# A change to a kernel

A Trainium2 kernel in raw Bass. Each change is traced through the code before it is run; then its result is given, and at the end why.

## The inputs

From the reference program:

~~~python
kernel_name = 'mk_prb_d1_jaxref_r8_1df775'
_drawn_inputs = setup_inputs
def setup_inputs(seed: int=0):
    np.random.seed(seed)
    _w = jnp.asarray
    def _L0_attn_setup():
        import jax, jax.numpy as jnp
        import numpy as np
        B, T, D, H = (4, 256, 128, 16)
        HD = D // H
        EPS = 1e-05
        NEG = 10000000000.0
        key = jax.random.key(seed)
        k1, k2, k3 = jax.random.split(key, 3)
        return {'target': jax.random.normal(k1, (B, T, D), dtype=jnp.float32), 'w_qkv': jax.random.normal(k2, (D, 3 * D), dtype=jnp.float32) * 0.02, 'w_proj': jax.random.normal(k3, (D, D), dtype=jnp.float32) * (0.02 / np.sqrt(24.0)), 'b_proj': jnp.zeros((D,), dtype=jnp.float32), 'ln_gamma': jnp.ones((D,), dtype=jnp.float32), 'ln_beta': jnp.zeros((D,), dtype=jnp.float32)}
    _L0_attn_in = _L0_attn_setup()
    def _L0_ffn_setup():
        import jax, jax.numpy as jnp
        import numpy as np
        E, D, MULT, K = (8, 128, 4, 2)
        B, S = (4, 256)
        H = MULT * D
        key = jax.random.key(seed)
        k0, k1, k2, k3 = jax.random.split(key, 4)
        x = jax.random.normal(k0, (B, S, D), dtype=jnp.float32)
        Wr = jax.random.normal(k1, (E, D), dtype=jnp.float32) * D ** (-0.5)
        W1 = jax.random.normal(k2, (E, D, H), dtype=jnp.float32) * D ** (-0.5)
        b1 = jnp.zeros((E, H), dtype=jnp.float32)
        W2 = jax.random.normal(k3, (E, H, D), dtype=jnp.float32) * H ** (-0.5)
        b2 = jnp.zeros((E, D), dtype=jnp.float32)
        return {'x': x, 'Wr': Wr, 'W1': W1, 'b1': b1, 'W2': W2, 'b2': b2}
    _L0_ffn_in = _L0_ffn_setup()
    _d = {'L0_attn_target': _L0_attn_in['target'], 'L0_attn_w_qkv': _L0_attn_in['w_qkv'], 'L0_attn_w_proj': _L0_attn_in['w_proj'], 'L0_attn_b_proj': _L0_attn_in['b_proj'], 'L0_attn_ln_gamma': _L0_attn_in['ln_gamma'], 'L0_attn_ln_beta': _L0_attn_in['ln_beta'], 'L0_ffn_Wr': _L0_ffn_in['Wr'], 'L0_ffn_W1': _L0_ffn_in['W1'], 'L0_ffn_b1': _L0_ffn_in['b1'], 'L0_ffn_W2': _L0_ffn_in['W2'], 'L0_ffn_b2': _L0_ffn_in['b2']}
    _x0 = _d['L0_attn_target']
    _d['L0_attn_target'] = jax.random.normal(jax.random.fold_in(jax.random.key(seed), 1), (32, 256, 128), dtype=_x0.dtype)
    del _x0
    return _d
def setup_inputs(seed=0):
    import zlib
    import numpy as np
    out = dict(_drawn_inputs(seed))
    spreads = {'L0_attn_b_proj': (0.0, 0.1),
     'L0_attn_ln_gamma': (1.0, 0.2),
     'L0_attn_ln_beta': (0.0, 0.1),
     'L0_ffn_b1': (0.0, 0.544),
     'L0_ffn_b2': (0.0, 0.371)}
    factors = {'L0_attn_w_qkv': 8.0, 'L0_attn_w_proj': 8.0}
    for name, (base, spread) in spreads.items():
        noise = np.random.default_rng([zlib.crc32(name.encode()), seed]).standard_normal(out[name].shape)
        drawn = base * np.exp(spread * noise) if base else spread * noise
        out[name] = jnp.asarray(drawn.astype(out[name].dtype))
    for name, factor in factors.items():
        out[name] = (out[name] * factor).astype(out[name].dtype)
    return out
~~~

## The kernel

This version passes the check below. Parts that the changes do not touch are left out, as marked.

~~~python
from contextlib import ExitStack
import concourse.bass as bass
from concourse import mybir
F32 = mybir.dt.float32
F16 = mybir.dt.float16
BF16 = mybir.dt.bfloat16
I32 = mybir.dt.int32
U32 = mybir.dt.uint32
ALU = mybir.AluOpType
ACT = mybir.ActivationFunctionType
AX = mybir.AxisListType
P = 128
def attention_and_moe(nc, x, w_qkv, w_proj, b_proj, gamma, beta, w_router, w1, b1, w2, b2, out):
    B, T, D = x.shape
    E, _, HID = w1.shape
    H = 16
    HD = D // H
    QT = T // P
    NT = B * QT
    HC = HID // P
    G, J = 4, 4
    ROWS = P // J
    SHIFT_ROW = 3
    LN_EPS = 1e-5
    SCALE = 1.0 / HD ** 0.5
    SHIFT_UNIT = 64.0
    MASKED = 32768.0
    S = 2 * P
    NS = B * T * 2 // S + E
    SW = D + 5
    NOWHERE = float(1 << 29)
    CHUNKS = 4
    TC = NT // CHUNKS
    assert D == P and QT == 2 and HD == 8 and G * J == H and ROWS == 4 * HD
    ctx = ExitStack()
    with ctx:
        def sb(name, shape, dt=F32):
            return ctx.enter_context(nc.sbuf_tensor(name, shape, dt))
        def sem(name):
            return ctx.enter_context(nc.semaphore(name))
        qk_rows = nc.dram_tensor("qk_rows", [2, 2, P, 4, T], F16).ap()
        parts_dram = nc.dram_tensor("parts_dram", [2 * B * T + NS * S, D], F32).ap()
        x_slots = nc.dram_tensor("x_slots", [NS * S, SW], F32).ap()
# ... lines 44 to 84 left out
        mv2 = sb("mv2", [P, QT, 2])
        rstd2 = sb("rstd2", [P, QT])
        y2 = sb("y2", [P, QT, D])
        PIECES = E
# ... lines 89 to 109 left out
        BITS = (E - 1).bit_length()
        UNROLL = 8
        FIELDS = UNROLL + 2
        RUNS = NS // UNROLL + 1
        assert NS % UNROLL == 0 and FIELDS * BITS < 31
        padded_experts = sb("padded_experts", [P, UNROLL * RUNS + 2])
        packed = sb("packed", [P, 2, RUNS])
# ... lines 117 to 133 left out
        Y_BUFS, DEST_BUFS = 4, 8
# ... lines 135 to 138 left out
        LAST_CHUNKS, PART_BUFS = 8, 4
        LC = NT // LAST_CHUNKS
        parts = xn_rows[:, :, :].rearrange("p t d -> p (t d)")[:, 0:NT * D].rearrange("p (b t d) -> p b t d", b=PART_BUFS, d=2 * D)
        wide = [ctx.enter_context(nc.psum_tensor(f"wide{i}", [P, 1024], F32)) for i in range(2)]
        logits = wide[0][:, 0:NT * E].rearrange("p (t e) -> p t e", e=E)
        bank = {n: ctx.enter_context(nc.psum_tensor(f"bank_{n}", [P, 512], F32)) for n in ("maxA", "maxB", "head", "misc")}
# ... lines 145 to 178 left out
        mv2_ready = sem("mv2_ready")
        rstd2_ready = sem("rstd2_ready")
        y2_ready = sem("y2_ready")
        y2_scaled = sem("y2_scaled")
# ... lines 183 to 212 left out
        PROJECT, MAXIMA, SOFT, FINISH, LAST = range(5)
        SEND = FINISH
        STAGES = 5
        USES = [
            ("maxA", "m0", MAXIMA), ("maxB", "m1", MAXIMA),
            ("misc", "qk", PROJECT),
            ("head", "o1", FINISH), ("maxA", "m2", MAXIMA), ("maxB", "m3", MAXIMA),
            ("misc", "v", MAXIMA), ("maxA", "m4", MAXIMA), ("wide0", "s0", SOFT),
            ("maxB", "m5", MAXIMA), ("wide1", "s1", SOFT), ("misc", "oT0", FINISH),
            ("maxA", "m6", MAXIMA), ("maxB", "m7", MAXIMA), ("wide0", "s2", SOFT),
            ("misc", "oT1", FINISH), ("maxA", "m8", MAXIMA), ("maxB", "m9", MAXIMA),
            ("head", "onT", FINISH), ("wide1", "s3", SOFT), ("maxA", "m10", MAXIMA),
            ("wide0", "s4", SOFT), ("maxB", "m11", MAXIMA), ("misc", "proj", FINISH), ("wide1", "s5", SOFT),
            ("head", "o0", SOFT), ("misc", "shift", MAXIMA),
        ]
        LAST_AFTER, SUM_AFTER, SEND_AFTER = "m11", "s0", ("m0", "m0")
        TAIL = 24
        assert (TAIL - STAGES + 1) % 2 == 0
        SCORES = [(0, (0,)), (0, (1,)), (1, (0, 1)), (0, (2,)), (0, (3,)), (1, (2, 3))]
        def has(s, stage):
            return 0 <= s - stage < B if isinstance(s, int) else True
        def use(s, what):
            name = next(n for n, w, _ in USES if w == what)
            mine = [(w, h) for n, w, h in USES if n == name]
            at = [w for w, h in mine if has(s, h)].index(what)
            per_stage = [(h, sum(x == h for _, x in mine)) for h in range(STAGES)]
            if isinstance(s, int):
                return name, at + sum(n * min(max(s - h, 0), B) for h, n in per_stage)
            return name, s * len(mine) + (at - sum(n * h for h, n in per_stage))
        def buf(name):
            return wide[int(name[-1])] if name.startswith("wide") else bank[name]
        def room(eng, s, what):
            name, before = use(s, what)
            if not isinstance(before, int) or before > 0:
                eng.wait_ge(emptied[name], before)
            return buf(name), filled[name]
        def full(eng, s, what):
            name, before = use(s, what)
            eng.wait_ge(filled[name], before + 1)
            return buf(name), emptied[name]
        def made(eng, s, what):
            name, before = use(s, what)
            eng.wait_ge(emptied[name], before + 1)
        def later(eng, sem_, count, when):
            if when:
                eng.wait_ge(sem_, count)
        def beyond(s, n):
            return s > n if isinstance(s, int) else True
        def steps(eng, step, after=((), ()), first_tile=None, written_out=False, in_loop=STAGES - 1):
            experts = None
            first_whole = in_loop if not written_out else TAIL
            count = TAIL - first_whole
            for s in range(1, first_whole):
                step(s, s % 2)
                for other in after[s] if s < len(after) else ():
                    other()
            if count:
                with eng.Fori(0, count // 2) as i:
                    for k in range(2):
                        step(i * 2 + (first_whole + k), k)
            for s in range(first_whole + count, B + STAGES - 1):
                if s == B + 2 and first_tile:
                    experts = first_tile()
                step(s, s % 2)
            return experts
        def experts_of(eng, i):
            return eng.value_load(packed_i[0:1, 0, bass.ds(i, 1)], min_val=0, max_val=(1 << FIELDS * BITS) - 1)
        def expert_of(experts, k, back):
            return (experts >> BITS * (k + 2 - back)) & (E - 1)
        def tiles(eng, step, load=True, experts=None, begun=0):
            for s in range(begun, UNROLL):
                step(s, s, experts)
            with eng.Fori(0, NS // UNROLL - 1) as i:
                experts = experts_of(eng, i + 1) if load else None
                for k in range(UNROLL):
                    step(i * UNROLL + (UNROLL + k), k, experts)
            experts = experts_of(eng, NS // UNROLL) if load else None
            step(NS, 0, experts)
            step(NS + 1, 1, experts)
        def first(s):
            return s < NS if isinstance(s, int) else True
        def hides(s):
            return 1 <= s <= NS if isinstance(s, int) else True
        def pieces(s):
            if not isinstance(s, int):
                return ()
            return [i for i in range(PIECES) if s == TAIL + i + (i == PIECES - 1)]
        def sends(s, what):
            if s < TAIL:
                places = SEND_AFTER
                begin = 2 * (s - SEND)
            else:
                places = ("m0", "m0", "m0") if (s - TAIL) % 2 == 0 else SEND_AFTER
                begin = 2 * (TAIL - SEND) + (5 * (s - TAIL) + 1) // 2
            return [t for u, t in enumerate(range(begin, begin + len(places))) if places[u] == what and 0 <= t < NT]
        def part_of(i, low):
            w, at = 2 * (2 * i // PIECES) + low, 2 * HID * (i % (PIECES // 2))
            return w_parts[:, w, at:at + 2 * HID]
        def second(s):
            return s >= 2 if isinstance(s, int) else True
        GROUPS = NT // 4
        ACT_GROUPS = 13
        ROUTER_SCALE = 64.0
        BETA_PARTS = 8
        ROUTE_PICKED = 11
        EXPERTS_PACKED = 16
        ROUTE_DONE = 27
        ROUTE_WEIGHTS = 31
        MOMENTS = [(0, 8), (8, 16), (16, 24), (24, 40), (40, 56), (56, 64)]
        assert NT == 64
        EARLY_AFTER = 4
        TRANSPOSED = ("maxA", "maxB", "head")
        def transposed(g):
            return bank[TRANSPOSED[g % 3]]
        def part_of_group(g, w):
            return xnT16[:, 2 * g:2 * g + 2, w, :]
        def wait_normed(eng, g):
            if g < ACT_GROUPS:
                eng.wait_ge(normed_act, g + 1)
            else:
                eng.wait_ge(normed_dve, g - ACT_GROUPS + 1)
        block = ctx.enter_context(nc.Block())
        @block.sync
        def _(sp):
# ... lines 337 to 340 left out
            def load_piece(i):
                w = w1[2 * i:2 * i + 2].rearrange("e p h -> p e h") if i < PIECES // 2 else \
                    w2[2 * i - PIECES:2 * i + 2 - PIECES].rearrange("e (c p) d -> p (e c) d", p=P)
                sp.dma_start(piece[i % 2].rearrange("p (a b) -> p a b", b=w.shape[2]), w).then_inc(piece_loaded[i % 2], 16)
            def fill_slots(begin, end):
                xs = x_slots.rearrange("(c p r) d -> c p (r d)", c=16, p=P)
                for c in range(begin, end):
                    sp.dma_start(xs[c, :, :], fill[:, :, :].rearrange("p r d -> p (r d)")).then_inc(slots_filled, 16)
            def load_experts():
                with nc.allow_non_contiguous_dma(reason="biases by hidden unit, once"):
                    sp.dma_start(b1_all[:, :, :], b1.rearrange("e (c p) -> p e c", p=P)).then_inc(expert_weights, 16)
                sp.dma_start(b2_twice[:, :, :], b2.rearrange("(o e) d -> o e d", o=1).to_broadcast([2, E, D])).then_inc(expert_weights, 16)
                for i in range(2):
                    load_piece(i)
            def load_half(b, par, h):
                gs = slice(2 * h, 2 * h + 2)
                qr = qk_rows[par, 0, :, :, :].rearrange("(g j d) t q -> j (d t) g q", g=G, j=J)
                kr = qk_rows[par, 1, :, :, :].rearrange("(g jd) t q -> (jd t) g q", g=G)
                for j in range(J):
                    rows = slice(ROWS * j, ROWS * (j + 1))
                    sp.dma_start(q_diag[rows, par, gs, j, :], qr[j, :, gs, :]).then_inc(half_loaded[h], 16)
                sp.dma_start(k_cat[:, par, gs, :], kr[:, gs, :]).then_inc(half_loaded[h], 16)
            def step(s, par):
                for i in pieces(s):
                    if 1 <= i < PIECES - 1:
                        sp.wait_ge(piece_low, i)
                        load_piece(i + 1)
                if has(s, PROJECT):
                    made(sp, s, "qk")
                    sp.nop(nofuse=True)
                    sp.wait_ge(qk_high_ready, s + 1)
                    sp.nop(nofuse=True)
                    sp.dma_start(qk_rows[par, :, :, :, :].rearrange("c p t q -> p c (t q)"),
                                 split[:, :, :].rearrange("p (c t) q -> p c (t q)", c=2)).then_inc(rows_stored, 16)
                    if has(s, SOFT):
                        name, before = use(s, "s2")
                        sp.wait_ge(filled[name], before + 1)
                    sp.wait_ge(rows_stored, s * 16 + 16)
                    sp.nop(nofuse=True)
                    load_half(s, par, 0)
                    if has(s, SOFT):
                        name, before = use(s, "s5")
                        sp.wait_ge(filled[name], before + 1)
                        sp.nop(nofuse=True)
                    load_half(s, par, 1)
                if has(s, MAXIMA):
                    b = s - MAXIMA
                    made(sp, s, "shift")
                    sp.nop(nofuse=True)
                    for j in range(J):
                        row = ROWS * j + SHIFT_ROW
# ... lines 392 to 403 left out
            def tile(s, k, experts):
                quad = k % 4
                if not first(s):
                    return
                later(sp, xg_used, s * 2 - 6, beyond(s, 3))
                sp.nop(nofuse=True)
                sp.dma_start(xg[:, quad, :, :], x_slots[bass.ds(s * S, S), :].rearrange("(t p) d -> p t d", p=P)).then_inc(xg_loaded[quad], 16)
            tiles(sp, tile, load=False)
# ... lines 412 to 416 left out
                    sp.wait_ge(out_ready, c - PART_BUFS + 1)
                sp.dma_start(parts[:, c % PART_BUFS, :, :], both[:, LC * c:LC * (c + 1), :]).then_inc(parts_loaded[c % PART_BUFS], 16)
        @block.gpsimd
        def _(pool):
            pool.memset(head_edge[:, :], 0.0).then_inc(consts, 1)
            pool.memset(eps[:, :], LN_EPS).then_inc(consts, 1)
            pool.memset(padded_experts[:, :], 0.0).then_inc(consts, 1)
            pool.memset(split[:, :, :], 0.0).then_inc(consts, 1)
            pool.memset(ident[:, :], 0.0).then_inc(consts, 1)
            pool.memset(ident16[:, :], 0.0).then_inc(consts, 1)
            pool.memset(mask16[:, :], 0.0).then_inc(consts, 1)
            pool.memset(half[:, :], -0.5).then_inc(consts, 1)
            pool.memset(ones[:, :], 1.0).then_inc(consts, 1)
            pool.memset(ones16[:, :], 1.0).then_inc(consts, 1)
            pool.memset(one_rows[:, :], 1.0).then_inc(consts, 1)
            pool.memset(after16[:, :], 0.0).then_inc(consts, 1)
            pool.wait_ge(consts, 12)
            pool.affine_select(out=head_edge[:, :], in_=head_edge[:, :], compare_op=ALU.not_equal, fill=1.0, base=0,
                               pattern=[[-HD, H]], channel_multiplier=1).then_inc(consts, 1)
            pool.affine_select(out=ident[:, :], in_=ident[:, :], compare_op=ALU.not_equal, fill=1.0, base=0,
                               pattern=[[-1, P]], channel_multiplier=1).then_inc(consts, 1)
            pool.affine_select(out=ident16[:, :], in_=ident16[:, :], compare_op=ALU.not_equal, fill=MASKED, base=0,
                               pattern=[[-1, P]], channel_multiplier=1).then_inc(consts, 1)
            pool.affine_select(out=mask16[:, :], in_=mask16[:, :], compare_op=ALU.is_ge, fill=-MASKED, base=0,
                               pattern=[[-1, P]], channel_multiplier=1).then_inc(consts, 1)
            pool.affine_select(out=after16[:, :], in_=after16[:, :], compare_op=ALU.is_gt, fill=-1.0, base=0,
                               pattern=[[1, P]], channel_multiplier=-1).then_inc(consts, 1)
            pool.iota(order[:, :], pattern=[[-1, E]], base=E, channel_multiplier=0,
                      allow_small_or_imprecise_dtypes=True).then_inc(consts, 1)
            pool.iota(tile_start[:, :], pattern=[[S, NS]], base=0, channel_multiplier=0,
                      allow_small_or_imprecise_dtypes=True).then_inc(consts, 1)
            pool.iota(xn_rows[:, :, D + 1], pattern=[[2 * P, NT]], base=0, channel_multiplier=2,
                      allow_small_or_imprecise_dtypes=True).then_inc(consts, 1)
            pool.memset(xn_rows[:, :, D + 3], 1.0).then_inc(consts, 1)
            pool.iota(minus_row[:, :], pattern=[[0, 1]], base=0, channel_multiplier=-1,
                      allow_small_or_imprecise_dtypes=True).then_inc(consts, 1)
            pool.iota(spare_row[:, :], pattern=[[P, NS * 2]], base=2 * B * T, channel_multiplier=1,
                      allow_small_or_imprecise_dtypes=True).then_inc(consts, 1)
            pool.memset(fill[:, :, :], 0.0).then_inc(consts, 1)
            pool.wait_ge(consts, 24)
            pool.memset(fill[:, :, D + 1], NOWHERE).then_inc(fill_ready, 1)
            for c, (begin, end) in enumerate(MOMENTS):
                if c < 2:
                    pool.memset(q_diag[:, 0, 2 * c:2 * c + 2, :, :], 0.0).then_inc(consts, 1)
                pool.wait_ge(var_ready, c + 1)
                pool.tensor_tensor(rstd[:, begin:end], var[:, begin:end], half[:, 0:end - begin], ALU.pow).then_inc(rstd_ready, 1)
                if c == 1:
                    pool.wait_ge(w_high, 1)
                    pool.tensor_tensor(w16[:, 1, :], wqkv[:, :], w16[:, 0, :], ALU.subtract).then_inc(w_low, 1)
                elif c == 2:
                    pool.memset(q_diag[:, 1, :, :, :], 0.0).then_inc(consts, 1)
                elif c == 3:
                    pool.memset(v_aug[:, :, :, :, :], 0.0).then_inc(consts, 1)
                    pool.wait_ge(consts, 28)
                    pool.memset(v_aug[:, :, :, :, HD:HD + 1], 1.0).then_inc(consts, 1)
            pool.memset(goes_on[:, :, :], 1.0).then_inc(consts, 1)
            pool.wait_ge(consts, 30)
            pool.memset(goes_on[:, :, 0], 0.0).then_inc(consts, 1)
            def add_beta(begin, count):
                mine = x_all[:, begin:begin + count, :]
                pool.tensor_tensor(mine, mine, beta_bc[:, :].rearrange("p (o d) -> p o d", o=1).to_broadcast([P, count, D]),
                                   ALU.add).then_inc(res_ready if begin + count == NT // 2 else offset_ready, 1)
            wait_normed(pool, ACT_GROUPS - 1)
            wait_normed(pool, GROUPS - 1)
            pool.wait_ge(weights_loaded, 64)
            pool.wait_ge(route, ROUTE_PICKED + 1)
            for c in range(BETA_PARTS // 2):
                add_beta(NT // BETA_PARTS * c, NT // BETA_PARTS)
            def send_tile(t):
                for c in range(2):
                    pool.indirect_dma_start(out=x_slots, out_offset=bass.IndirectOffsetOnAxis(ap=slot_i[:, t, c:c + 1], axis=0),
                                            in_=xn_rows[:, t, :], in_offset=None).then_inc(sent[t % 2], 16)
            def mask(s, u):
                made(pool, s, f"s{u}")
                pool.nop(nofuse=True)
                n, width = (J, T) if SCORES[u][0] == 0 else (2 * J, P)
                part = probs[:, u, :].rearrange("p (j q) -> p j q", q=width)[:, :, 0:P]
                pool.affine_select(out=part, in_=part, compare_op=ALU.is_ge, fill=0.0, base=0,
                                   pattern=[[0, n], [1, P]], channel_multiplier=-1).then_inc(probs_ready, 1)
            def add_normed(b):
                pool.wait_ge(y2_scaled, b * QT + QT)
                mine = x_all[:, b * QT:(b + 1) * QT, :]
                pool.tensor_tensor(mine, mine, y2[:, :, :], ALU.add).then_inc(res_ready, 1)
            def powers(s):
                b = s - LAST
                pool.wait_ge(mv2_ready, b * 3 + 3)
                pool.tensor_tensor(rstd2[:, :], mv2[:, :, 1], half[:, 0:QT], ALU.pow).then_inc(rstd2_ready, 1)
            def sums(s):
                b = s - FINISH
                if has(s - 1, FINISH):
                    made(pool, s - 1, "proj")
                pool.tensor_tensor(xpb[:, :, :], xn_all[:, bass.ds(b * QT, QT), :],
                                   bproj_bc[:, :].rearrange("p (o d) -> p o d", o=1).to_broadcast([P, QT, D]), ALU.add).then_inc(xpb_ready, 1)
            def step(s, par):
                if isinstance(s, int) and s == SEND:
                    pool.wait_ge(slots_filled, 256)
                    pool.wait_ge(route, ROUTE_WEIGHTS)
                for _, what, stage_ in USES:
                    if what[0] == "s" and what != "shift" and has(s, SOFT):
                        mask(s, int(what[1:]))
                    for t in sends(s, what):
                        send_tile(t)
                    if what == "m0" and 5 <= s < 5 + B // 2:
                        add_beta(QT * (B // 2 + s - 5), QT)
                    if what == SUM_AFTER and has(s - 1, LAST):
                        add_normed(s - 1 - LAST)
                    if what == SUM_AFTER and has(s, LAST):
                        powers(s)
                    if what == SUM_AFTER and has(s, FINISH):
                        sums(s)
                if s == B + LAST - 1:
                    add_normed(s - LAST)
            steps(pool, step, written_out=True)
            def tile(s, k, experts):
                if second(s):
                    of = (k - 2) % DEST_BUFS
                    pool.wait_ge(y_ready, s * 2 - 2)
                    pool.nop(nofuse=True)
                    for t in range(2):
                        pool.indirect_dma_start(out=parts_dram, out_offset=bass.IndirectOffsetOnAxis(ap=dest[:, of, t:t + 1].bitcast(U32), axis=0),
                                                in_=y[:, of % Y_BUFS, t, :], in_offset=None).then_inc(placed[of], 16)
            tiles(pool, tile, load=False)
        @block.scalar
        def _(act):
            act.dma_start(wr[:, :], w_router).then_inc(router_loaded, 16)
            act.dma_start(wqkv[:, :], w_qkv).then_inc(qkv_loaded, 16)
            act.dma_start(wp[:, :], w_proj).then_inc(weights_loaded, 16)
            act.dma_start(bproj_bc[:, :], b_proj.rearrange("(o d) -> o d", o=1).to_broadcast([P, D])).then_inc(weights_loaded, 16)
            act.dma_start(gamma_bc[:, :], gamma.rearrange("(o d) -> o d", o=1).to_broadcast([P, D])).then_inc(weights_loaded, 16)
            act.dma_start(beta_bc[:, :], beta.rearrange("(o d) -> o d", o=1).to_broadcast([P, D])).then_inc(weights_loaded, 16)
            act.wait_ge(qkv_loaded, 16)
            act.activation(w16[:, 0, :], wqkv[:, :], ACT.Copy).then_inc(w_high, 1)
            act.wait_ge(wrT_filled, 1)
            act.activation(wr16[:, 0, :], bank["head"][:, 0:E], ACT.Copy, scale=ROUTER_SCALE).then_inc(wr_high, 1)
            def high_group(g):
                act.wait_ge(xnT_filled, g + 1)
                act.activation(part_of_group(g, 0), transposed(g)[:, :].rearrange("p (b q) -> p b q", b=2), ACT.Copy).then_inc(x_high, 1)
            def exp_of_logits():
                act.wait_ge(less_top, 2)
                act.activation(prob[:, :, :], prob[:, :, :], ACT.Exp, scale=1.0 / ROUTER_SCALE).then_inc(exp_router, 1)
                act.activation(top[:, 1, :], top[:, 1, :], ACT.Exp, scale=1.0 / ROUTER_SCALE).then_inc(exp_router, 1)
            def copy(s, what, dst, cols, rows=P, scale=1.0):
                ps, empty = full(act, s, what)
                act.activation(dst, ps[0:rows, 0:cols], ACT.Copy, scale=scale).then_inc(empty, 1)
            def exp(s, u):
                ps, empty = full(act, s, f"s{u}")
                act.activation(probs[:, u, :], ps[:, :], ACT.Exp, scale=SCALE).then_inc(empty, 1)
            def high_piece(i):
                act.wait_ge(piece_loaded[i % 2], 16 * (i // 2 + 1))
                act.activation(part_of(i, 0), piece[i % 2], ACT.Copy).then_inc(piece_high, 1)
            def step(s, par):
                for _, what, stage_ in USES:
                    if not has(s, stage_):
                        pass
                    elif what == "qk":
                        ps, _ = full(act, s, what)
                        later(act, rows_stored, s * 16, beyond(s, 0))
                        act.activation(split[:, 0:5:4, :], ps[:, :].rearrange("p (c q) -> p c q", c=2), ACT.Copy).then_inc(qk_hi_ready, 1)
                    elif what == "v":
                        ps, empty = full(act, s, what)
                        act.activation(v_aug[:, 1 - par, :, :, 0:HD],
                                       ps[:, 0:QT * D].rearrange("p (t h d) -> p t h d", t=QT, h=H), ACT.Copy).then_inc(empty, 1)
                        for i in pieces(s):
                            high_piece(i)
                    elif what in ("o0", "o1"):
                        ps, empty = full(act, s, what)
                        half_ = int(what[1:])
                        act.activation(o_T[:, 2 * half_:2 * half_ + 2, :], ps[:, :], ACT.Copy).then_inc(empty, 1)
                    elif what == "onT":
                        copy(s, what, o_nT[:, :], T)
                    elif what == "shift":
                        copy(s, what, shift_T[:, :], T, rows=H, scale=1.0 / SHIFT_UNIT)
                    elif what[0] == "s":
                        exp(s, int(what[1:]))
                if has(s, LAST):
                    b = s - LAST
                    act.wait_ge(rstd2_ready, b * 1 + 1)
                    act.wait_ge(y2_ready, b * QT + (QT + 1))
                    for t in range(QT):
                        act.activation(y2[:, t, :], y2[:, t, :], ACT.Copy, scale=rstd2[:, t:t + 1]).then_inc(y2_scaled, 1)
            def hidden(s, par, e, half_):
                act.wait_ge(h_filled, s * 2 + (half_ + 1))
                for c in range(HC // 2 * half_, HC // 2 * (half_ + 1)):
                    act.activation(hT[:, par, c, :], wide[par][:, S * c:S * (c + 1)], ACT.Gelu,
                                   bias=b1_all[:, bass.ds(e, 1), c:c + 1].rearrange("p a b -> p (a b)")).then_inc(h_ready, 1)
            def high_hidden(s, par, half_):
                cs = slice(HC // 2 * half_, HC // 2 * (half_ + 1))
                act.wait_ge(h_ready, s * HC + HC // 2 * (half_ + 1))
                act.activation(hT_parts[:, par, 0, cs, :], hT[:, par, cs, :], ACT.Copy).then_inc(h_high, 1)
            def tile(s, k, experts):
                quad = k % 4
                par = quad % 2
                if hides(s):
                    hidden(s - 1, 1 - par, expert_of(experts, k, 1), 0)
                if first(s):
                    act.wait_ge(xg_T_filled, s + 1)
                    act.activation(xgT[:, par, 0, :], bank[("maxA", "misc")[par]][:, 0:S], ACT.Copy).then_inc(xg_T_high, 1)
                if hides(s):
                    high_hidden(s - 1, 1 - par, 0)
                    hidden(s - 1, 1 - par, expert_of(experts, k, 1), 1)
                if second(s):
                    of = (k - 2) % DEST_BUFS
                    before = (k - 2 - Y_BUFS) % DEST_BUFS
                    later(act, placed[before], (s - k) * 4 + (32 if k >= 2 + Y_BUFS else 0), beyond(s, 1 + Y_BUFS))
                    act.wait_ge(xg_used, s * 2 - 2)
                    act.wait_ge(y_filled, s - 1)
                    for t in range(2):
                        act.activation(y[:, of % Y_BUFS, t, :], bank[("head", "maxB")[par]][:, D * t:D * (t + 1)], ACT.Copy,
                                       scale=chosen[:, of, t, 0:1]).then_inc(y_ready, 1)
            def first_tile():
                act.wait_ge(expert_weights, 32)
                act.wait_ge(packing, EXPERTS_PACKED)
                experts = experts_of(act, 0)
                tile(0, 0, experts)
                return experts
# ... lines 632 to 651 left out
        def _(dve):
            V = nc.vector
# ... lines 654 to 658 left out
            def normalise_group(g):
                for t in range(4 * g, 4 * g + 4):
                    ins = V.tensor_scalar(xn_all[:, t, :], x_all[:, t, :], mean[:, t:t + 1], rstd[:, t:t + 1], ALU.subtract, ALU.mult)
                ins.then_inc(normed_dve, 1)
            def low_group(g):
                dve.wait_ge(x_high, g + 1)
                V.tensor_tensor(part_of_group(g, 1), transposed(g)[:, :].rearrange("p (b q) -> p b q", b=2), part_of_group(g, 0),
                                ALU.subtract).then_inc(x_low, 1)
            def low_router():
                dve.wait_ge(wr_high, 1)
                V.scalar_tensor_tensor(out=wr16[:, 1, :], in0=bank["head"][:, 0:E], scalar=ROUTER_SCALE, in1=wr16[:, 0, :],
                                       op0=ALU.mult, op1=ALU.subtract).then_inc(wr_low, 1)
            def tiles_moments(begin, end):
                for t in range(begin, end):
                    if t % 8 == 0:
                        dve.wait_ge(x_loaded[t // 8], 16)
                    V.bn_stats(stats[:, t, :], x_all[:, t, :]).then_inc(prep, 1)
# ... lines 676 to 695 left out
            def offsets(c):
                cols = slice(*MOMENTS[c])
                dve.wait_ge(rstd_ready, c + 1)
                V.scalar_tensor_tensor(out=offset[:, cols], in0=mean[:, cols], scalar=-0.5, in1=rstd[:, cols],
                                       op0=ALU.mult, op1=ALU.mult).then_inc(moments_ready, 1)
            route_count = 0
            def then(ins):
                nonlocal route_count
                route_count += 1
                ins.then_inc(route, 1)
                dve.wait_ge(route, route_count)
            def over_experts(a):
                return a.rearrange("p (t o) -> p t o", o=1).to_broadcast([P, NT, E])
            def over_tiles(a, n_):
                return a.rearrange("p (o e) -> p o e", o=1).to_broadcast([P, n_, E])
# ... lines 711 to 727 left out
                nonlocal route_count
                V.tensor_tensor(prob[:, :, :], logits[:, :, :], over_experts(top[:, 0, :]), ALU.subtract).then_inc(less_top, 1)
                V.tensor_tensor(top[:, 1, :], top[:, 1, :], top[:, 0, :], ALU.subtract).then_inc(less_top, 1)
                dve.wait_ge(route_counts, 1)
                total = wide[1][:, 512:1024]
                then(V.tensor_reduce(padded[:, :], total.rearrange("p (e t) -> p e t", e=E), axis=AX.X, op=ALU.add))
                then(V.tensor_scalar(padded_i[:, :], padded[:, :], float(S - 1), None, ALU.add))
                then(V.tensor_scalar(padded_i[:, :], padded_i[:, :], S.bit_length() - 1, None, ALU.logical_shift_right))
                then(V.tensor_scalar(padded[:, :], padded_i[:, :], float(S), None, ALU.mult))
                then(V.tensor_tensor_scan(ends[:, :], ones[:, 0:E], padded[:, :], 0.0, ALU.mult, ALU.add))
                then(V.tensor_tensor(padded[:, :], ends[:, :], padded[:, :], ALU.subtract))
                first_tile_total = total.rearrange("p (e t) -> p e t", e=E)[:, :, 0]
                then(V.tensor_tensor(first_tile_total, first_tile_total, padded[:, :], ALU.add))
                dve.wait_ge(consts, 31)
                then(V.tensor_tensor_scan(place_by_expert[:, :, :].rearrange("p e t -> p (e t)"), goes_on[:, :, :].rearrange("p e t -> p (e t)"), total, 0.0,
                                          ALU.mult, ALU.add))
                then(V.tensor_tensor(rank[:, :, :], wide[1][:, 0:512].rearrange("p (t e) -> p t e", e=E),
                                     place_by_expert[:, :, :].rearrange("p e t -> p t e"), ALU.add))
                for c in range(2):
                    V.tensor_tensor((others, place)[c][:, :, :], pick16[:, c, :, :], rank[:, :, :], ALU.mult).then_inc(route, 1)
                    route_count += 1
                for c in range(2):
                    dve.wait_ge(route, route_count - 1)
                    V.tensor_reduce(slot[:, c, :], (others, place)[c][:, :, :], axis=AX.X, op=ALU.add).then_inc(route, 1)
                    route_count += 1
                for c in range(2):
                    dve.wait_ge(route, route_count - 1)
                    then(V.tensor_copy(slot_i[:, :, c], slot[:, c, :]))
                assert route_count == ROUTE_DONE, route_count
            def weights():
                nonlocal route_count
                dve.wait_ge(exp_router, 2)
                then(V.tensor_reduce(red[:, :], prob[:, :, :], axis=AX.X, op=ALU.add))
                V.tensor_scalar(xn_rows[:, :, D + 4], best[:, 0, :], -1.0, float(E), ALU.mult, ALU.add).then_inc(route, 1)
                route_count += 1
                then(V.reciprocal(xn_rows[:, :, D], red[:, :]))
                then(V.scalar_tensor_tensor(out=xn_rows[:, :, D + 2], in0=top[:, 1, :], scalar=-1.0, in1=xn_rows[:, :, D],
                                            op0=ALU.add, op1=ALU.mult))
                assert route_count == ROUTE_WEIGHTS, route_count
            packing_count = 0
            def then_pack(ins):
                nonlocal packing_count
                packing_count += 1
                ins.then_inc(packing, 1)
                dve.wait_ge(packing, packing_count)
            def pack_experts(part):
                if part == 0:
                    dve.wait_ge(slots_filled, 256)
                    then_pack(V.tensor_tensor(past[:, :, :], tile_start[:, :].rearrange("p (t o) -> p t o", o=1).to_broadcast([P, NS, E]),
                                              over_tiles(ends[:, :], NS), ALU.is_ge))
                    then_pack(V.tensor_reduce(expert[:, :], past[:, :, :], axis=AX.X, op=ALU.add))
                    then_pack(V.tensor_scalar(padded_experts[:, 2:2 + NS], expert[:, :], float(E - 1), None, ALU.min))
                for j in (range(0, 0), range(0, 4), range(4, 8), range(8, FIELDS))[part]:
                    u, place = divmod(j, FIELDS // 2)
                    field = padded_experts[:, j:j + UNROLL * (RUNS - 1) + 1:UNROLL]
                    if place == 0:
                        then_pack(V.tensor_copy(packed[:, u, :], field))
                    else:
                        then_pack(V.scalar_tensor_tensor(out=packed[:, u, :], in0=field, scalar=float(1 << BITS * place), in1=packed[:, u, :],
                                                    op0=ALU.mult, op1=ALU.add))
                if part == 3:
                    then_pack(V.tensor_copy(packed_i[:, :, :], packed[:, :, :]))
                    then_pack(V.tensor_scalar(packed_i[:, 1, :], packed_i[:, 1, :], BITS * FIELDS // 2, None, ALU.logical_shift_left))
                    then_pack(V.tensor_tensor(packed_i[:, 0, :], packed_i[:, 0, :], packed_i[:, 1, :], ALU.bitwise_or))
                    assert packing_count == EXPERTS_PACKED, packing_count
            FAR = 1e38
            def maximum(s, m):
                ps, empty = full(dve, s, f"m{m}")
                g, u = divmod(m, 3)
                if u == 0:
                    dst, nh = shift[:, 0, :, g], 4
                else:
                    dst, nh = shift[:, 1, 2 * (u - 1):2 * u, g], 2
                V.tensor_reduce(dst, ps[:, :].rearrange("p (j k) -> p j k", j=nh), axis=AX.X, op=ALU.max,
                                negate=True).then_inc(empty, 1)
            def normalise(s, t):
                ps, empty = full(dve, s, f"oT{t}")
                heads = ps[:, :].rearrange("p (h r) -> p h r", r=ROWS)
                V.reciprocal(rden[:, :], heads[:, :, HD]).then_inc(rden_ready, 1)
                dve.wait_ge(rden_ready, (s - FINISH) * 2 + (t + 1))
                V.tensor_tensor(o_n[:, t, :, :], heads[:, :, 0:HD],
                                rden[:, :].rearrange("p (h o) -> p h o", o=1).to_broadcast([P, H, HD]), ALU.mult).then_inc(empty, 1)
            def low_parts(s):
                ps, empty = full(dve, s, "qk")
                dve.wait_ge(qk_hi_ready, s + 1)
                V.tensor_tensor(split[:, 2:6:3, :], ps[:, :].rearrange("p (c q) -> p c q", c=2),
                                split[:, 0:5:4, :], ALU.subtract).then_inc(empty, 1)
                V.tensor_copy(split[:, 1:7:5, :], split[:, 0:5:4, :]).then_inc(qk_high_ready, 1)
            def add_and_measure(s):
                b = s - FINISH
                ps, empty = full(dve, s, "proj")
                dve.wait_ge(xpb_ready, b * 1 + 1)
                if has(s, LAST):
                    dve.wait_ge(y2_ready, (s - LAST) * QT + (QT + 1))
                V.tensor_tensor(x2[:, :, :], ps[:, 0:QT * D].rearrange("p (t d) -> p t d", t=QT), xpb[:, :, :], ALU.add).then_inc(empty, 1)
                made(dve, s, "proj")
                for t in range(QT):
                    V.bn_stats(st2[:, t, :], x2[:, t, :]).then_inc(st2_ready, 1)
                dve.wait_ge(st2_ready, b * 2 + 2)
                dve.nop(nofuse=True)
                for t in range(QT):
                    V.bn_aggr(mv2[:, t, :], st2[:, t, :]).then_inc(mv2_ready, 1)
                dve.wait_ge(mv2_ready, b * 3 + 2)
                V.tensor_scalar(mv2[:, :, 1], mv2[:, :, 1], LN_EPS, None, ALU.add).then_inc(mv2_ready, 1)
            def last(s):
                b = s - LAST
                dve.wait_ge(res_ready, b * 1 + 1)
                for t in range(QT):
                    V.scalar_tensor_tensor(out=y2[:, t, :], in0=x2[:, t, :], scalar=mv2[:, t, 0:1], in1=gamma_bc[:, :],
                                           op0=ALU.subtract, op1=ALU.mult).then_inc(y2_ready, 1)
            def step(s, par):
                for _, what, stage_ in USES:
                    if not has(s, stage_):
                        pass
                    elif what[0] == "m":
                        maximum(s, int(what[1:]))
                    elif what == "qk":
                        low_parts(s)
                    elif what[:2] == "oT":
                        normalise(s, int(what[2:]))
                        if what == "oT1" and isinstance(s, int) and s == B + 1:
                            split_b2()
                    elif what == "proj":
                        add_and_measure(s)
                        for i in pieces(s) if isinstance(s, int) else ():
                            low_piece(i)
                    if what == LAST_AFTER and has(s, LAST):
                        last(s)
                if isinstance(s, int) and s == SOFT:
                    weights()
                if isinstance(s, int) and FINISH < s <= FINISH + 4:
                    pack_experts(s - FINISH - 1)
            def low_piece(i):
                dve.wait_ge(piece_high, i + 1)
                V.tensor_tensor(part_of(i, 1), piece[i % 2], part_of(i, 0), ALU.subtract).then_inc(piece_low, 1)
            def split_b2():
                dve.wait_ge(rows_stored, 16 * B)
                dve.wait_ge(expert_weights, 32)
                V.memset(b2_parts[:, :, :], 0.0).then_inc(b2_ready, 1)
                V.tensor_copy(b2_high[0:2, :, :], b2_twice[:, :, :]).then_inc(b2_ready, 1)
                dve.wait_ge(b2_ready, 2)
                V.scalar_tensor_tensor(out=b2_parts[0:2, :, :], in0=b2_high[0:2, :, :], scalar=minus_row[:, :], in1=b2_twice[:, :, :],
                                       op0=ALU.mult, op1=ALU.add).then_inc(b2_ready, 1)
            def low_hidden(s, par, half_):
                cs = slice(HC // 2 * half_, HC // 2 * (half_ + 1))
                if half_ == 0:
                    dve.wait_ge(h_high, s + 1)
                else:
                    dve.wait_ge(h_ready, s * HC + HC)
                    V.tensor_copy(hT_parts[:, par, 0, cs, :], hT[:, par, cs, :]).then_inc(h_high_2, 1)
                    dve.wait_ge(h_high_2, s + 1)
                V.tensor_tensor(hT_parts[:, par, 1, cs, :], hT[:, par, cs, :], hT_parts[:, par, 0, cs, :],
                                ALU.subtract).then_inc(h_parts_ready, 1)
            def tile(s, k, experts):
                quad = k % 4
                par = quad % 2
                if first(s):
                    dve.wait_ge(xg_loaded[quad], (s - quad) * 4 + 16)
                    V.scalar_tensor_tensor(out=chosen[:, k, :, :], in0=xg[:, quad, :, D + 4:D + 5].to_broadcast([P, 2, 2]),
                                           scalar=padded_experts[:, bass.ds(s + 2, 1)], in1=xg[:, quad, :, D + 2:D + 4],
                                           op0=ALU.not_equal, op1=ALU.mult).then_inc(choosing, 1)
                    dve.wait_ge(choosing, s + 1)
                    V.tensor_tensor(chosen[:, k, :, :], chosen[:, k, :, :], xg[:, quad, :, D:D + 2], ALU.add).then_inc(xg_used, 1)
                    dve.wait_ge(xg_T_high, s + 1)
                    V.tensor_tensor(xgT[:, par, 1, :], bank[("maxA", "misc")[par]][:, 0:S], xgT[:, par, 0, :], ALU.subtract).then_inc(xg_T_ready, 1)
                    later(dve, placed[k], (s - k) * 4, beyond(s, DEST_BUFS - 1))
                    dve.wait_ge(xg_used, s * 2 + 1)
                    V.tensor_tensor(dest[:, k, :], chosen[:, k, :, 1], spare_row[:, bass.ds(s * 2, 2)], ALU.min).then_inc(xg_used, 1)
                if hides(s):
                    low_hidden(s - 1, 1 - par, 0)
                    low_hidden(s - 1, 1 - par, 1)
            def half_of_mean(c):
                nonlocal prep_count
                V.tensor_scalar(mean[:, 4 * c:], mean[:, 4 * c:], 0.5, None, ALU.mult).then_inc(prep, 1)
                prep_count += 1
                dve.wait_ge(prep, prep_count)
            tiles_moments(0, 8)
            moments(0)
            tiles_moments(8, 12)
            offsets(0)
            tiles_moments(12, 16)
            moments(1)
            tiles_moments(16, 20)
            offsets(1)
            low_router()
            tiles_moments(20, 24)
            moments(2)
            tiles_moments(24, 28)
            low_group(0)
            offsets(2)
            tiles_moments(28, 32)
            low_group(1)
            tiles_moments(32, 40)
            moments(3)
            low_group(2)
            tiles_moments(40, 48)
            offsets(3)
            low_group(3)
            tiles_moments(48, 56)
            moments(4)
            low_group(4)
# ... lines 929 to 942 left out
            picks()
            steps(dve, step, in_loop=FINISH + 5, after=((), (places,)), first_tile=lambda: tile(0, 0, None))
            tiles(dve, tile, load=False, begun=1)
            dve.wait_ge(res_ready, B + 1)
# ... lines 947 to 955 left out
        def _(pe):
            M = nc.tensor.matmul
# ... lines 958 to 960 left out
            PRODUCTS = ((0, 0), (0, 1), (1, 0))
            def router(g):
                pe.wait_ge(x_low, g + 1)
                for t in range(4 * g, 4 * g + 4):
                    for n_, (xp, wp_) in enumerate(PRODUCTS):
                        last = M(logits[:, t, :], xnT16[:, t // 2, xp, P * (t % 2):P * (t % 2 + 1)], wr16[:, wp_, :],
                                 start=(n_ == 0), stop=(n_ == 2), skip_group_check=True)
                if g == GROUPS - 1:
                    last.then_inc(logits_filled, 1)
            def count_picks():
                pe.wait_ge(route, ROUTE_PICKED + 1)
                for n_, (counting, order_) in enumerate(((after16, "p t e -> p (t e)"), (ones16, "p t e -> p e t"))):
                    for c in range(2):
                        last = M(wide[1][:, 512 * n_:512 * (n_ + 1)], counting[:, :], pick16[:, c, :, :].rearrange(order_),
                                 start=(c == 0), stop=(c == 1))
                last.then_inc(route_counts, 1)
            def step(s, par):
# ... lines 978 to 1018 left out
                def project_qk():
                    ps, fill_ = room(pe, s, "qk")
                    for c in range(2):
                        for n_, (wp_, xp) in enumerate(PRODUCTS):
                            last = M(ps[:, T * c:T * (c + 1)], w16[:, wp_, D * c:D * (c + 1)],
                                     xnT16[:, bass.ds(s, 1), xp, :].rearrange("p a q -> p (a q)"), start=(n_ == 0), stop=(n_ == 2))
                    last.then_inc(fill_, 1)
                def project_v():
                    ps, fill_ = room(pe, s, "v")
                    for t in range(QT):
                        for n_, (xp, wp_) in enumerate(PRODUCTS):
                            last = M(ps[:, D * t:D * (t + 1)], xnT16[:, bass.ds(s - 1, 1), xp, P * t:P * (t + 1)].rearrange("p a q -> p (a q)"),
                                     w16[:, wp_, 2 * D:3 * D], start=(n_ == 0), stop=(n_ == 2))
                    last.then_inc(fill_, 1)
                def transpose_sums(t):
                    ps, fill_ = room(pe, s, f"oT{t}")
                    if t == 0:
                        made(pe, s, "o1")
                    for g in range(G):
                        last = nc.tensor.transpose(ps[:, P * g:P * (g + 1)], o_T[:, g, P * t:P * (t + 1)], ident[:, :])
                    last.then_inc(fill_, 1)
                def transpose_shifts():
                    made(pe, s, "m10")
                    made(pe, s, "m11")
                    ps, fill_ = room(pe, s, "shift")
                    for t in range(QT):
                        last = nc.tensor.transpose(ps[0:H, P * t:P * (t + 1)],
                                                   shift[:, t, :, :].rearrange("p j g -> p (j g)"), ident[:, :])
                    last.then_inc(fill_, 1)
                def transpose_normed():
                    made(pe, s, "oT1")
                    ps, fill_ = room(pe, s, "onT")
                    for t in range(QT):
                        last = nc.tensor.transpose(ps[:, P * t:P * (t + 1)], o_n[:, t, :, :].rearrange("p h d -> p (h d)"), ident[:, :])
                    last.then_inc(fill_, 1)
                def project_out():
                    made(pe, s, "onT")
                    ps, fill_ = room(pe, s, "proj")
                    for t in range(QT):
                        last = M(ps[:, D * t:D * (t + 1)], o_nT[:, P * t:P * (t + 1)], wp[:, :], start=True, stop=True)
                    last.then_inc(fill_, 1)
                for _, what, stage_ in USES:
                    if not has(s, stage_):
                        continue
                    if what == "o1":
                        values(1, 1 - par, (s - FINISH) * 6 + 6)
                    elif what == "o0":
                        made(pe, s - 1, "v")
                        values(0, par, b * 6 + 3)
                    elif what[0] == "m":
                        if what in ("m0", "m6"):
                            pe.wait_ge(half_loaded[what == "m6"], (s - MAXIMA) * 80 + 80)
                        maxima(int(what[1:]))
                    elif what[0] == "s" and what != "shift":
                        if what == "s0":
                            if isinstance(s, int) and s == SOFT:
                                pe.wait_ge(route, ROUTE_DONE)
                            pe.wait_ge(shift_loaded, b * (16 * J) + 16 * J)
# ... lines 1077 to 1082 left out
            def all_emptied(names):
                for name in names:
                    pe.wait_ge(emptied[name], B * sum(n == name for n, _, _ in USES))
            def tile(s, k, experts):
# ... lines 1087 to 1095 left out
                if second(s):
# ... lines 1097 to 1101 left out
                    for c in range(HC):
                        if c % 2 == 0:
                            pe.wait_ge(h_parts_ready, s * 2 + (c // 2 - 3))
                        for t in range(2):
                            for n_, (hp, wp_) in enumerate(PRODUCTS):
                                last = M(results[:, D * t:D * (t + 1)], hT_parts[:, par, hp, c, P * t:P * (t + 1)],
                                         w2_parts[:, wp_, bass.ds(e_2, 1), c, :].rearrange("p a d -> p (a d)"),
                                         start=False, stop=(c == HC - 1 and n_ == 2), skip_group_check=True)
                    last.then_inc(y_filled, 1)
                if first(s):
# ... lines 1112 to 1118 left out
            def first_tile():
                all_emptied(("maxA", "wide0"))
                pe.wait_ge(piece_low, PIECES)
                pe.wait_ge(b2_ready, 3)
                pe.wait_ge(packing, EXPERTS_PACKED)
                experts = experts_of(pe, 0)
                tile(0, 0, experts)
                return experts
# ... lines 1127 to 1147 left out
_INS = {
# ... lines 1149 to 1152 left out
def kernel(**inputs):
# ... lines 1154 to 1158 left out
    for name, short in _INS.items():
        a = np.ascontiguousarray(inputs[name])
        arrays[f"in_{short}"] = a
        args[short] = nc.dram_tensor(f"in_{short}", a.shape, mybir.dt.from_np(a.dtype), kind="ExternalInput").ap()
    out = nc.dram_tensor("out_0", inputs["L0_attn_target"].shape, F32, kind="ExternalOutput").ap()
# ... lines 1164 to 1167 left out
~~~

## The check

Each version is built for the chip and then run in the instruction-level simulator with its race detector on. The run must end, and the outputs must be finite and agree with the reference within bounds. A version can fail by a data race, a semaphore race, a deadlock, NaN or inf, wrong values, a read of memory that it has not written, or a refusal by the build. The simulator fills memory that was never written with NaN and refuses most reads of bytes that still belong to an earlier tile.

## Change 1, to the kernel above

~~~diff
--- before.py
+++ after.py
@@ -514,6 +514,8 @@
                 for _, what, stage_ in USES:
                     if what[0] == "s" and what != "shift" and has(s, SOFT):
                         mask(s, int(what[1:]))
+                    if what == "m0" and has(s, FINISH):
+                        sums(s)
                     for t in sends(s, what):
                         send_tile(t)
                     if what == "m0" and 5 <= s < 5 + B // 2:
@@ -522,8 +524,6 @@
                         add_normed(s - 1 - LAST)
                     if what == SUM_AFTER and has(s, LAST):
                         powers(s)
-                    if what == SUM_AFTER and has(s, FINISH):
-                        sums(s)
                 if s == B + LAST - 1:
                     add_normed(s - LAST)
             steps(pool, step, written_out=True)
@@ -825,6 +825,9 @@
                     V.bn_stats(st2[:, t, :], x2[:, t, :]).then_inc(st2_ready, 1)
                 dve.wait_ge(st2_ready, b * 2 + 2)
                 dve.nop(nofuse=True)
+                if has(s, LAST):
+                    dve.wait_ge(rstd2_ready, (s - LAST) * 1 + 1)
+                    dve.nop(nofuse=True)
                 for t in range(QT):
                     V.bn_aggr(mv2[:, t, :], st2[:, t, :]).then_inc(mv2_ready, 1)
                 dve.wait_ge(mv2_ready, b * 3 + 2)
~~~

### Trace

1. Inventory.
 - Hunk 1, Pool `step`: adds `sums(s)` at `m0`, before the sends. It touches `xpb`, `xn_all`, `bproj_bc`, `xpb_ready` and the wait on `emptied["misc"]`.
 - Hunk 2, Pool `step`: removes `sums(s)` after `powers(s)` at `s0`.
 - Hunk 3, Vector `add_and_measure`: adds a wait on `rstd2_ready` and a nop, before `bn_aggr` writes `mv2`.

2. Ranges. B = 32, FINISH = 3, LAST = 4, and Pool steps are written out for s = 1..35. `has(s, FINISH)` holds for 3..34. Each has exactly one `m0`, so `sums` still runs 32 times, with b = 0..31. `xpb_ready` ends at 32, and Vector waits for b + 1. The count is unchanged.

3. Can the earlier `sums` overwrite `xpb` while Vector reads it? `xpb` has one buffer. For s = 4, `made(pool, 3, "proj")` waits for the increment `.then_inc(empty, 1)` on the Vector add that reads `xpb`. The same holds at s = 20 (proj of 19) and s = 34 (proj of 33). At s = 3 there is no earlier reader. The wait moved with the function, so this closes.

4. Are the sources of `sums` ready at s = 3? `wait_normed(pool, ACT_GROUPS - 1)`, `wait_normed(pool, GROUPS - 1)` and `weights_loaded` at 64 come before the steps on Pool. At s == SEND = 3 the waits for `slots_filled` 256 and `route` 31 stand ahead of the loop too, so they still cover both `sums` and the first send. Any buffer sharing in the left-out declarations is not visible.

5. What did the old placement order? Old Pool sequence in step s: `add_normed(s-5)`, `powers(s)`, `sums(s)`. Vector's wait for `xpb_ready` therefore implied that `powers(s)` had read `mv2[:, :, 1]`. Now `xpb_ready` comes first, so does `bn_aggr` for batch s-3 overwrite `mv2` of batch s-4 under that read?
 At s = 4, `powers(4)` waits `mv2_ready` 3 and raises `rstd2_ready` to 1. The new Vector wait is (4-4)+1 = 1, before both `bn_aggr`. At s = 20 both values are 17; at s = 34 both are 31. At s = 3 nothing earlier read `mv2`, and `has(3, LAST)` is false. `powers(35)` reads batch 31, which no measurement follows. The increment sits on the reading instruction itself, so the `mv2` hazard closes.

6. Did `xpb_ready` guard anything else? `x2` is read by `last(s)` on Vector, and `y2_ready` is waited for before the add. `y2` is rewritten by `last(s)` only after `res_ready` = s-3: one from `add_beta` plus `add_normed(0..s-5)`. For s = 5 that is 2, after `add_normed(0)`. `rstd2` is rewritten by `powers(s)` after `add_normed(s-5)` waited `y2_scaled` for both ScalarE reads of the previous batch. These do not rely on `sums`. `st2` stays on Vector with its own semaphore wait before aggregation.

7. Can Pool now block too early? At the head of step s it waits for proj of s-1. That add needs `xpb_ready` s-3, from `sums(s-1)`, and `last(s-1)`, needing `res_ready` s-4. The latest contributor is `add_normed(s-6)`, issued in Pool step s-1. The preceding measurement, s-2, needs `rstd2_ready` from `powers(s-2)`. TensorE reaches proj of s-1 before s5 of s-1, and nothing printed on that route needs a mask or send of Pool step s. No cycle.

8. Does the new Vector wait make one? `powers(s)` needs mask s0, `add_normed(s-5)` and the previous measurement. Vector formerly waited on `xpb_ready`, behind that same prefix. The dependency set is not larger. `last(s)` stands before proj on Vector and feeds ScalarE, whose batch s-4 scaling is not needed by `powers(s)`.

9. Semaphore ambiguity: `rstd2_ready` has a single incrementer, once per batch, on one queue. ScalarE waits on the same numbers. In Vector's loop, s runs from 8 to 23, and `(s - LAST) * 1 + 1` is the affine form ScalarE uses. `emptied["misc"]` is raised from two engines, but TensorE's `room` makes each use wait for all preceding emptyings, so the proj count cannot be met by a later use.

10. Legality and neighbours: `sums` keeps its SBUF operands, legal for GpSimd. Its new neighbours are the indirect sends, `mask`, `add_beta` and, at s = 34, `add_normed`, which read `xn_rows`, `slot_i`, `probs`, `x_all`, `beta_bc` and `y2`, none written by it. So no Pool instruction reads its output across cores. The `mv2` read waits on a Vector semaphore. No memory was added.

11. Weighing: the riskiest new access is `bn_aggr` into `mv2` while `powers` may still read it. `dve.wait_ge(rstd2_ready, (s - LAST) * 1 + 1)` closes it, and the `proj` wait closes `xpb`. Only aliases in left-out lines remain uncertain. The forecast is a pass.

Verdict before the run: it passes the check (chance of passing: 93 in 100).

### Result

The version passed the check. It also gave the right result on a Trainium2 chip.

## Why change 1 passed

A near version failed with a data race:

~~~text
RaceCondition: Single-core race (core 0)
WRITE(mv2) without proper synchronization with prior op READ(mv2) which is Pool instruction #72, but this WRITE is only synchronized with Pool instructions through #66.
Prior Instruction I-811 :  PL TensorTensor wait:S[mv2_ready]>=3 out=[dt.float32@rstd2_set:[[2, 128], [1, 2]]] in=[dt.float32@mv2_set+1:[[4, 128], [2, 2]], dt.float32@half_set:[[16, 128], [1, 2]]] op=AluOpType.pow  update:S[rstd2_ready]++1
Current Instruction I-3976 : DVE BNStatsAggregate out=[dt.float32@mv2_set:[[4, 128], [1, 2]]] in=[dt.float32@st2_set:[[12, 128], [1, 6]]]  update:S[mv2_ready]++1
~~~

From that version to this one:

~~~diff
--- before.py
+++ after.py
@@ -826,4 +826,7 @@
                 dve.wait_ge(st2_ready, b * 2 + 2)
                 dve.nop(nofuse=True)
+                if has(s, LAST):
+                    dve.wait_ge(rstd2_ready, (s - LAST) * 1 + 1)
+                    dve.nop(nofuse=True)
                 for t in range(QT):
                     V.bn_aggr(mv2[:, t, :], st2[:, t, :]).then_inc(mv2_ready, 1)
~~~

The risk is `mv2`, which has one buffer. At s = 4, `powers(4)` on Pool reads `mv2[:, :, 1]` of batch 0, and Vector's `bn_aggr` then overwrites it with batch 1.

In the kernel before the change, `sums(s)` followed `powers(s)` on Pool, so Vector's wait on `xpb_ready` in `add_and_measure` also covered that read. With `sums(s)` moved to `m0`, its increment comes before the read and no longer says anything about it.

The near version shows this. I-811, the Pool power that waits `S[mv2_ready]>=3`, reads `mv2` as Pool instruction #72. I-3976, the Vector `BNStatsAggregate`, was ordered only through Pool #66.

The added `dve.wait_ge(rstd2_ready, (s - LAST) * 1 + 1)` asks for 1 at s = 4, and that increment is attached to the reading instruction itself. `xpb` stays safe because `made(pool, s - 1, "proj")` stands inside `sums` and moved with it.

The deciding rule comes from the message and the code: a write on one engine must be ordered after another engine's read of the same bytes. The architecture page of the Trainium skill agrees that engines synchronize only through semaphores. The chip run, separate from the simulator's pass, also gave the right result.

The trace in hindsight. The forecast was right. Step 5 decided it: it named the order lost when `sums` moved ahead of `powers`, and closed it with waits of 1, 17 and 31 at s = 4, 20 and 34, which recount correctly. Step 3 closed the `xpb` overwrite by the wait that travels with `sums`. The pass settles the doubt in steps 4 and 11 about aliases in left-out declarations, as far as the check exercises them. The freedom from cycles in steps 7 and 8 leaned partly on TensorE and loop lines that are left out, and the completed run supports it.

To carry over. When a producer is moved earlier on its queue, list every instruction it used to follow there, and check whether another engine's wait on its semaphore also protected a single buffer read by one of them. Such a read by a compute instruction is covered by a wait on its own completion increment, or on that of a compute instruction that still follows it on its queue.
